# A change to a kernel

A Trainium2 kernel in raw Bass. Each change is traced through the code before it is run; then its result is given, and at the end why.

## The inputs

From the reference program:

~~~python
kernel_name = 'mk_macaron_d1_jaxref_r8_7181f5'
~~~

The reference program's inputs, by name, type and shape:

~~~text
L0_attn_x: float32 [8, 512, 128]
L0_attn_W_q: float32 [128, 128]
L0_attn_W_k: float32 [128, 128]
L0_attn_W_v: float32 [128, 128]
L0_attn_W_o: float32 [128, 128]
L0_ffn_ln1_g: float32 [128]
L0_ffn_ln1_b: float32 [128]
L0_ffn_Wqkv: float32 [128, 384]
L0_ffn_bqkv: float32 [384]
L0_ffn_Wo: float32 [128, 128]
L0_ffn_bo: float32 [128]
L0_ffn_ln2_g: float32 [128]
L0_ffn_ln2_b: float32 [128]
L0_ffn_gate_w: float32 [128, 8]
L0_ffn_W1: float32 [8, 128, 512]
L0_ffn_b1: float32 [8, 512]
L0_ffn_W2: float32 [8, 512, 128]
L0_ffn_b2: float32 [8, 128]
L0_ffn_rW1: float32 [128, 512]
L0_ffn_rb1: float32 [512]
L0_ffn_rW2: float32 [512, 128]
L0_ffn_rb2: float32 [128]
L0_ffn_coef_w: float32 [128, 2]
L0_ffn_coef_b: float32 [2]
~~~

## The kernel

This version passes the check below. Parts that the changes do not touch are left out, as marked.

~~~python
from contextlib import ExitStack
import concourse.bass as bass
from concourse import mybir
F32 = mybir.dt.float32
BF16 = mybir.dt.bfloat16
I32 = mybir.dt.int32
U32 = mybir.dt.uint32
ALU = mybir.AluOpType
ACT = mybir.ActivationFunctionType
AX = mybir.AxisListType
P = 128
BATCH, SEQ, D = 8, 512, 128
HEADS, DH = 16, 8
TOKENS = BATCH * SEQ
TILES = TOKENS // P
TPB = SEQ // P
EXPERTS, FFN = 8, 512
FC = FFN // P
PARTS = 3
EPS = 1e-5
SCALE = float(DH) ** -0.5
Q_SLOTS = [(0, 3), (0, 2), (0, 1)]
K_SLOTS = [0, 0, 0, 1, 1, 2]
SLOT_ROWS = DH * len(K_SLOTS)
MAX_ROW = 96
VW = DH + 1
HALF = HEADS // 2
ROWS = 256
SLOTS = TOKENS // ROWS + EXPERTS - 1
# ... lines 30 to 32 left out
PACK = B2_AT + D
def guard_first(r):
    return not (isinstance(r, int) and r <= 1)
def bcast_free(ap, n):
    return ap.unsqueeze(2).to_broadcast([ap.shape[0], ap.shape[1], n])
class Core:
    def __init__(self, nc, ctx, args):
        def sb(name, shape, dt=F32):
            return ctx.enter_context(nc.sbuf_tensor(name, shape, dt))
# ... lines 42 to 65 left out
        def dram(name, shape, dt):
            return nc.dram_tensor(name, shape, dt).ap()
# ... lines 68 to 75 left out
    def sem(self, name):
        self.sems.append(self.nc.alloc_semaphore(name))
        return self.sems[-1]
    def end_layer(self):
        self.nc.clear_and_free_semaphores(self.sems)
        self.nc.all_engine_barrier()
        self.sems = []
def setup(k):
    nc, a = k.nc, k.a
    with ExitStack() as ctx:
# ... lines 86 to 89 left out
        zero = ctx.enter_context(nc.sbuf_tensor("zero", [P, ROWS], F32))
# ... lines 91 to 103 left out
        def _(sp):
            for dst, src in loads:
                sp.dma_start(dst, src).then_inc(loaded, 16)
            sp.wait_ge(zeroed, 2)
            sp.dma_start(k.sorted_dram.rearrange("(a p r) d -> p a (r d)", p=P, r=2),
                         zero[:].unsqueeze(1).to_broadcast([P, SLOTS, ROWS])).then_inc(rows_zeroed, 16)
            sp.wait_ge(loaded, 16 * len(loads))
            sp.wait_ge(rows_zeroed, 16)
        @block.gpsimd
        def _(pool):
            pool.memset(k.ident[:], 0.0).then_inc(filled, 1)
            pool.wait_ge(filled, 1)
            pool.affine_select(out=k.ident[:], in_=k.ident[:], compare_op=ALU.not_equal, fill=1.0,
                               base=0, pattern=[[-1, P]], channel_multiplier=1).then_inc(filled, 1)
            pool.wait_ge(filled, 2)
        @block.vector
        def _(dve):
            dve.memset(k.ones_row[:], 1.0).then_inc(zeroed, 1)
            dve.memset(zero[:], 0.0).then_inc(zeroed, 1)
            for t in (*k.q_stack, *k.k_stack):
                dve.memset(t[:], 0.0).then_inc(zeroed, 1)
            dve.wait_ge(zeroed, 6)
            for t in k.k_stack:
                dve.memset(t[MAX_ROW:MAX_ROW + PARTS, :, :], 1.0).then_inc(zeroed, 1)
            dve.wait_ge(loaded, 16 * len(loads))
            dve.tensor_copy(k.before_ones[:], k.marks[:, 0]).then_inc(zeroed, 1)
            dve.tensor_copy(k.all_ones[:], k.marks[:, 1]).then_inc(zeroed, 1)
            dve.wait_ge(zeroed, 10)
def layernorm(k, src, dst, name):
    nc = k.nc
    C = 4
    TC = TILES // C
    with ExitStack() as ctx:
        def sb(n, shape):
            return ctx.enter_context(nc.sbuf_tensor(f"{name}_{n}", shape, F32))
# ... lines 139 to 145 left out
        def _(act):
            for c in range(C):
                act.wait_ge(centered, c + 1)
                if c >= 2:
                    act.wait_ge(summed, c - 1)
                act.activation(square[:, c % 2], dst[:, c * TC:(c + 1) * TC, :],
                               ACT.Square).then_inc(squared, 1)
            act.wait_ge(summed, C + 1)
            act.activation(sd[:], var[:], ACT.Sqrt).then_inc(rooted, 1)
        @block.vector
        def _(dve):
            n = 0
            for c in range(C):
                dve.tensor_reduce(total[:, c * TC:(c + 1) * TC], src[:, c * TC:(c + 1) * TC, :],
                                  AX.X, ALU.add).then_inc(done, 1)
            n += C
            dve.wait_ge(done, n)
            dve.tensor_scalar(total[:], total[:], -1.0 / D, None, ALU.mult).then_inc(done, 1)
            n += 1
            dve.wait_ge(done, n)
            for c in range(C):
                s = slice(c * TC, (c + 1) * TC)
                dve.tensor_tensor(dst[:, s, :], src[:, s, :], bcast_free(total[:, s], D),
                                  ALU.add).then_inc(centered, 1)
            for c in range(C):
                dve.wait_ge(squared, c + 1)
                dve.tensor_reduce(var[:, c * TC:(c + 1) * TC], square[:, c % 2], AX.X,
                                  ALU.add).then_inc(summed, 1)
            dve.wait_ge(summed, C)
            dve.tensor_scalar(var[:], var[:], 1.0 / D, EPS, ALU.mult, ALU.add).then_inc(summed, 1)
            dve.wait_ge(summed, C + 1)
            dve.wait_ge(rooted, 1)
            dve.reciprocal(r[:], sd[:]).then_inc(done, 1)
            for out, x0, x1 in ((t, r, r), (t, t, var)):
                n += 1
                dve.wait_ge(done, n)
                dve.tensor_tensor(out[:], x0[:], x1[:], ALU.mult).then_inc(done, 1)
            n += 1
            dve.wait_ge(done, n)
            dve.tensor_scalar(t[:], t[:], -0.5, 1.5, ALU.mult, ALU.add).then_inc(done, 1)
            n += 1
            dve.wait_ge(done, n)
            dve.tensor_tensor(r[:], r[:], t[:], ALU.mult).then_inc(done, 1)
            n += 1
            dve.wait_ge(done, n)
            dve.wait_ge(centered, C)
            for c in range(C):
                s = slice(c * TC, (c + 1) * TC)
                dve.tensor_tensor(dst[:, s, :], dst[:, s, :], bcast_free(r[:, s], D),
                                  ALU.mult).then_inc(done, 1)
            dve.wait_ge(done, n + C)
def to_features(k, src, gain, bias, name):
    nc = k.nc
    with ExitStack() as ctx:
        ps = ctx.enter_context(nc.psum_tensor(f"{name}_ps", [P, BATCH, SEQ], F32))
# ... lines 201 to 204 left out
        def _(pe):
            for t in range(TILES):
                last = pe.transpose(ps[:, t // TPB, (t % TPB) * P:(t % TPB + 1) * P], src[:, t, :],
                                    k.ident[:])
                if t % TPB == TPB - 1:
                    last.then_inc(turned, 1)
        @block.scalar
        def _(act):
            for b in range(0, BATCH, 2):
                act.wait_ge(turned, b + 1)
                act.activation(k.x_feat[:, b * SEQ:(b + 1) * SEQ], ps[:, b], ACT.Identity,
                               scale=gain, bias=bias).then_inc(moved, 1)
        @block.vector
        def _(dve):
            for b in range(1, BATCH, 2):
                dve.wait_ge(turned, b + 1)
                dve.tensor_scalar(k.x_feat[:, b * SEQ:(b + 1) * SEQ], ps[:, b], gain, bias,
                                  ALU.mult, ALU.add).then_inc(moved, 1)
            dve.wait_ge(moved, BATCH)
def project(k, rope, name):
    nc = k.nc
    RING = 3
    with ExitStack() as ctx:
        def sb(n, shape, dt=F32):
            return ctx.enter_context(nc.sbuf_tensor(f"{name}_{n}", shape, dt))
        def sem(n):
            return k.sem(f"{name}_{n}")
        ps = ctx.enter_context(nc.psum_tensor(f"{name}_ps", [P, RING, 2, SEQ], F32))
        ps_v = ctx.enter_context(nc.psum_tensor(f"{name}_psv", [P, 2, SEQ], F32))
# ... lines 234 to 248 left out
        def _(sp):
            if rope:
                sp.dma_start(table[:], k.a["rope"].rearrange("s p t -> p s t")).then_inc(t_loaded, 16)
                sp.wait_ge(t_loaded, 16)
            for n, (b, s) in enumerate(items):
                sp.wait_ge(third, n + 1)
                for i in range(PARTS):
                    sp.dma_start((k.q_dram, k.k_dram)[s][b, :, i],
                                 part[:, n % 2, i, :]).then_inc(stored[n % 2], 16)
                if s == 1:
                    sp.wait_ge(v_moved, b + 1)
                    sp.dma_start(k.v_dram[b], v_out[:, b % 2].rearrange("p t h w -> p (t h w)")
                                 ).then_inc(v_stored[b % 2], 16)
            for i in range(2):
                sp.wait_ge(stored[i], 16 * PARTS * BATCH)
                sp.wait_ge(v_stored[i], 16 * BATCH // 2)
        @block.tensor
        def _(pe):
            for n, (b, s) in enumerate(items):
                x = k.x_feat[:, b * SEQ:(b + 1) * SEQ]
                if n >= RING:
                    pe.wait_ge(taken, n - RING + 1)
                if rope:
                    pe.matmul(ps[:, n % RING, 0], k.a_w[:, 2 * s, :], x, start=True, stop=True)
                    pe.matmul(ps[:, n % RING, 1], k.a_w[:, 2 * s + 1, :], x, start=True,
                              stop=True).then_inc(projected, 1)
                else:
                    pe.matmul(ps[:, n % RING, 0], k.w_qkv[:, s * D:(s + 1) * D], x, start=True,
                              stop=True).then_inc(projected, 1)
                if s == 0:
                    if b >= 2:
                        pe.wait_ge(v_moved, b - 1)
                    for t in range(TPB):
                        out = ps_v[:, b % 2, t * P:(t + 1) * P]
                        xt = x[:, t * P:(t + 1) * P]
                        if rope:
                            last = pe.matmul(out, xt, k.a_w[:, 4, :], start=True, stop=True)
                        else:
                            pe.matmul(out, xt, k.w_qkv[:, 2 * D:], start=True, stop=False)
                            last = pe.matmul(out, k.ones_row[:], k.b_v[:], start=False, stop=True)
                    last.then_inc(v_done, 1)
        @block.scalar
        def _(act):
            def v_move(b):
                act.wait_ge(v_done, b + 1)
                act.wait_ge(v_ones, 1)
                if b >= 2:
                    act.wait_ge(v_stored[b % 2], 16 * (b // 2))
                act.copy(v_out[:, b % 2, :, :, 0:DH],
                         ps_v[:, b % 2].rearrange("p (t h d) -> p t h d", t=TPB, d=DH)
                         ).then_inc(v_moved, 1)
            def make_whole(n):
                act.wait_ge(projected, n + 1)
                if n >= 2:
                    act.wait_ge(less1, n - 1)
                act.activation(full[:, n % 2], ps[:, n % RING, 0], ACT.Identity,
                               bias=k.b_qk[:, n % 2:n % 2 + 1]).then_inc(taken, 1)
            for n, (b, s) in enumerate(items):
                if not rope:
                    make_whole(n)
                    act.wait_ge(taken, n + 1)
                else:
                    act.wait_ge(whole, n + 1)
                if n >= 2:
                    act.wait_ge(stored[n % 2], 16 * PARTS * (n // 2))
                act.copy(part[:, n % 2, 0, :], full[:, n % 2]).then_inc(first, 1)
                if s == 0:
                    v_move(b)
                act.wait_ge(less1, n + 1)
                act.copy(part[:, n % 2, 1, :], rest[:, n % 2]).then_inc(second, 1)
        @block.vector
        def _(dve):
            dve.memset(v_out[:, :, :, :, DH:], 1.0).then_inc(v_ones, 1)
            if rope:
                dve.wait_ge(t_loaded, 16)
            for n in range(len(items)):
                if rope:
                    dve.wait_ge(projected, n + 1)
                    if n >= 2:
                        dve.wait_ge(whole, n - 1)
                    dve.tensor_tensor(turn[:, n % 2, 0], ps[:, n % RING, 0], table[:, 0],
                                      ALU.mult).then_inc(rotated, 1)
                    dve.tensor_tensor(turn[:, n % 2, 1], ps[:, n % RING, 1], table[:, 1],
                                      ALU.mult).then_inc(taken, 1)
                dve.wait_ge(first, n + 1)
                if n >= 2:
                    dve.wait_ge(third, n - 1)
                dve.tensor_tensor(rest[:, n % 2], full[:, n % 2], part[:, n % 2, 0, :],
                                  ALU.subtract).then_inc(less1, 1)
        @block.gpsimd
        def _(pool):
            for n in range(len(items)):
                if rope:
                    pool.wait_ge(rotated, n + 1)
                    pool.wait_ge(taken, n + 1)
                    if n >= 2:
                        pool.wait_ge(less1, n - 1)
                    pool.tensor_tensor(full[:, n % 2], turn[:, n % 2, 0], turn[:, n % 2, 1],
                                       ALU.add).then_inc(whole, 1)
                pool.wait_ge(second, n + 1)
                pool.tensor_tensor(part[:, n % 2, 2, :], rest[:, n % 2], part[:, n % 2, 1, :],
                                   ALU.subtract).then_inc(third, 1)
def attend(k, name):
    nc = k.nc
    UNITS = 2 * HEADS
    GROUPS = HEADS // 4
    MAXES = HEADS * TPB
    HM = MAXES // 2
    RING = 3
    TURN = (HM + TPB, MAXES + 1)
    LOADS = len(Q_SLOTS) + len(K_SLOTS)
    with ExitStack() as ctx:
        def sb(n, shape, dt=F32):
            return ctx.enter_context(nc.sbuf_tensor(f"{name}_{n}", shape, dt))
        def pb(n, shape):
            return ctx.enter_context(nc.psum_tensor(f"{name}_{n}", shape, F32))
        def sem(n):
            return k.sem(f"{name}_{n}")
        ps_q = pb("ps_q", [P, RING, SEQ])
        ps_k = pb("ps_k", [P, 2, 2, SEQ])
        ps_o = pb("ps_o", [P, SEQ])
        probs = sb("probs", [P, 8, 2, SEQ])
        v_sb = [sb(f"v{i}", [P, TPB, HEADS, VW]) for i in range(2)]
# ... lines 372 to 375 left out
        maxes = sb("maxes", [P, MAXES])
# ... lines 377 to 380 left out
        v_loaded, o_zeroed = map(sem, ("v_loaded", "o_zeroed"))
        q_scored, q_maxed = map(sem, ("q_scored", "q_maxed"))
        m_turned, m_moved, m_first, m_less, m_second, m_split = map(sem, (
            "m_turned", "m_moved", "m_first", "m_less", "m_second", "m_split"))
        m_loaded = [sem("m_loaded0"), sem("m_loaded1")]
        k_scored, exp_done, pv_done, o_moved = map(sem, ("k_scored", "exp_done", "pv_done", "o_moved"))
        o_stored, n_loaded, d_loaded, d_inverted, d_stored, d_spread, o_divided = map(sem, (
            "o_stored", "n_loaded", "d_loaded", "d_inverted", "d_stored", "d_spread", "o_divided"))
        block = ctx.enter_context(nc.Block())
        def rounds(eng, one):
            one(0, 0, True, False)
            one(1, 1, True, True)
            with eng.Fori(1, BATCH // 2 - 1) as i:
                one(2 * i, 0, True, True)
                one(2 * i + 1, 1, True, True)
            one(BATCH - 2, 0, True, True)
            one(BATCH - 1, 1, True, True)
            one(BATCH, 0, False, True)
        def load_stack(sp, b, par, half):
            h = slice(half * HALF, (half + 1) * HALF)
            row = 0
            for p0, np_ in Q_SLOTS:
                sp.dma_start(k.q_stack[par][row:row + np_ * DH, h, :],
                             k.q_dram[b, h, p0:p0 + np_].rearrange("h i d t -> (i d) h t")
                             ).then_inc(loaded[half], 16)
                row += np_ * DH
            for s, p0 in enumerate(K_SLOTS):
                sp.dma_start(k.k_stack[par][s * DH:(s + 1) * DH, h, :],
                             k.k_dram[b, h, p0].rearrange("h d t -> d h t")
                             ).then_inc(loaded[half], 16)
        def load_max(sp, b, par, half):
            sp.wait_ge(m_split, 2 * b + half + 1)
            for i in range(PARTS):
                sp.dma_start(k.q_stack[par][MAX_ROW + i:MAX_ROW + i + 1, half * HALF:(half + 1) * HALF, :],
                             m_part[:, half, i, :]).then_inc(m_loaded[half], 16)
        o_rows = k.o_dram.rearrange("(g c) (j t) -> j g c t", g=4, j=GROUPS)
        def regroup(sp, count):
            sp.wait_ge(o_moved, GROUPS * count)
            sp.dma_start(k.o_dram, o_sb[:].rearrange("p j t -> p (j t)")).then_inc(o_stored, 16)
            sp.wait_ge(o_stored, 16 * count)
            for j in range(GROUPS):
                sp.dma_start(den[32 * j:32 * j + 32, :],
                             o_rows[j, :, DH, :].rearrange("g (c t) -> g c t", c=DH)
                             ).then_inc(d_loaded, 16)
                sp.dma_start(o_num[32 * j:32 * j + 32, :], o_rows[j, :, 0:DH, :]).then_inc(n_loaded, 16)
        def spread(sp, count):
            sp.wait_ge(d_inverted, count)
            sp.dma_start(k.d_dram.rearrange("h (c t) -> (h c) t", c=DH), den[:]).then_inc(d_stored, 16)
            sp.wait_ge(d_stored, 16 * count)
            sp.dma_start(o_den[:], k.d_dram.unsqueeze(1).to_broadcast([HEADS, DH, SEQ])
                         ).then_inc(d_spread, 16)
        @block.sync
        def _(sp):
            load_stack(sp, 0, 0, 0)
            load_stack(sp, 0, 0, 1)
            def one(r, par, pass1, pass2):
                if pass2:
                    load_max(sp, r - 1, 1 - par, 1)
                if pass1:
                    if pass2:
                        sp.wait_ge(v_loaded, 16 * r)
                        sp.wait_ge(pv_done, 8 * r - 8)
                    sp.dma_start(v_sb[par][:].rearrange("p t h w -> p (t h w)"),
                                 k.v_dram[r]).then_inc(v_loaded, 16)
                if guard_first(r):
                    spread(sp, r - 1)
                last = isinstance(r, int) and r >= BATCH - 1
                if not last:
                    if pass2:
                        sp.wait_ge(k_scored, UNITS * r - UNITS + UNITS // 2)
                    else:
                        sp.wait_ge(loaded[0], 16 * LOADS)
                    load_stack(sp, r + 1, 1 - par, 0)
                if pass1:
                    load_max(sp, r, par, 0)
                if not last:
                    if pass2:
                        sp.wait_ge(k_scored, UNITS * r)
                    else:
                        sp.wait_ge(loaded[1], 16 * LOADS)
                    load_stack(sp, r + 1, 1 - par, 1)
                if pass2:
                    regroup(sp, r)
            rounds(sp, one)
            spread(sp, BATCH)
        @block.tensor
        def _(pe):
            def await_slot(r, u, later):
                if u < RING and not later:
                    return
                before = u - RING
                if before % (MAXES + 2) in TURN:
                    pe.wait_ge(m_moved, 2 * r + (1 if before == TURN[0] else 0))
                else:
                    pe.wait_ge(q_maxed, MAXES * r + before + 1 - (before > TURN[0]) + (before < 0))
            def score_queries(r, par, n, later):
                h, t = n // TPB, n % TPB
                u = n + (n >= TURN[0])
                if n == 0:
                    pe.wait_ge(loaded[0], 16 * LOADS * (r + 1))
                if n == HM:
                    pe.wait_ge(loaded[1], 16 * LOADS * (r + 1))
                await_slot(r, u, later)
                pe.matmul(ps_q[:, u % RING], k.q_stack[par][0:MAX_ROW, h, t * P:(t + 1) * P],
                          k.k_stack[par][0:MAX_ROW, h, :], start=True, stop=True).then_inc(q_scored, 1)
            def turn_maxes(r, half, later):
                u = TURN[half]
                await_slot(r, u, later)
                pe.wait_ge(q_maxed, MAXES * r + HM * (half + 1))
                pe.transpose(ps_q[0:HM, u % RING, 0:P], maxes[:, half * HM:(half + 1) * HM],
                             k.ident[:]).then_inc(m_turned, 1)
            def score_keys(r, par, w):
                b2 = r - 1
                j, half, g = w // 8, w % 8 // 4, w % 4
                head = 4 * j + g
                if w == 0:
                    pe.wait_ge(m_loaded[0], 16 * PARTS * r)
                if w == UNITS // 2:
                    pe.wait_ge(m_loaded[1], 16 * PARTS * r)
                if w >= 2 or guard_first(r):
                    pe.wait_ge(exp_done, UNITS * b2 + w - 1)
                for i in range(2):
                    kt = 2 * half + i
                    last = pe.matmul(ps_k[:, w % 2, i], k.k_stack[1 - par][:, head, kt * P:(kt + 1) * P],
                                     k.q_stack[1 - par][:, head, :], start=True, stop=True)
                last.then_inc(k_scored, 1)
            def apply_v(r, par, v, i):
                b2 = r - 1
                j, half = v // 2, v % 2
                if i == 0:
                    pe.wait_ge(exp_done, UNITS * b2 + 4 * v + 4)
                    if v == 0:
                        pe.wait_ge(o_zeroed, 1)
                        pe.wait_ge(v_loaded, 16 * r)
                    if half == 0 and (j > 0 or guard_first(r)):
                        pe.wait_ge(o_moved, GROUPS * b2 + j)
                for g in range(4):
                    last = pe.matmul(
                        ps_o[32 * g:32 * g + VW, :], v_sb[1 - par][:, 2 * half + i, 4 * j + g, :],
                        probs[:, 4 * half + g, i, :], start=(half == 0 and i == 0),
                        stop=(half == 1 and i == 1), tile_position=(0, 32 * g))
                if i == 1:
                    last.then_inc(pv_done, 1)
            def one(r, par, pass1, pass2):
                for h in range(HEADS):
                    for w in (2 * h, 2 * h + 1):
                        if pass2:
                            score_keys(r, par, w)
                        if pass1:
                            score_queries(r, par, 2 * w, pass2)
                            score_queries(r, par, 2 * w + 1, pass2)
                        if pass2 and w >= 4:
                            if w % 2 == 0:
                                apply_v(r, par, w // 4 - 1, w % 4 // 2)
                    if pass1 and h == HALF:
                        turn_maxes(r, 0, pass2)
                if pass2:
                    apply_v(r, par, 7, 0)
                    apply_v(r, par, 7, 1)
                if pass1:
                    turn_maxes(r, 1, pass2)
            rounds(pe, one)
        @block.vector
        def _(dve):
            dve.memset(ps_o[:], 0.0).then_inc(o_zeroed, 1)
            def invert(count):
                dve.wait_ge(d_loaded, 16 * GROUPS * count)
                dve.reciprocal(den[:], den[:]).then_inc(d_inverted, 1)
            def one(r, par, pass1, pass2):
                for n in range(MAXES):
                    if pass1:
                        dve.wait_ge(q_scored, MAXES * r + n + 1)
                        dve.tensor_reduce(maxes[:, n:n + 1], ps_q[:, (n + (n >= TURN[0])) % RING], AX.X,
                                          ALU.max).then_inc(q_maxed, 1)
                    if guard_first(r) and n == 12:
                        invert(r - 1)
            rounds(dve, one)
            invert(BATCH)
        @block.scalar
        def _(act):
            def move_o(r, j):
                b2 = r - 1
                act.wait_ge(pv_done, 8 * b2 + 2 * j + 2)
                if j == 0 and guard_first(r):
                    act.wait_ge(o_divided, b2)
                act.copy(o_sb[:, j, :], ps_o[:]).then_inc(o_moved, 1)
            def move_max(r, half, later):
                act.wait_ge(m_turned, 2 * r + half + 1)
                if half or later:
                    act.wait_ge(m_split, 2 * r + half)
                act.mul(m_row[:], ps_q[0:HM, TURN[half] % RING, 0:P], -1.0).then_inc(m_first, 1)
                if later:
                    act.wait_ge(m_loaded[half], 16 * PARTS * r)
                act.wait_ge(m_first, 2 * r + half + 1)
                act.mul(m_part[:, half, 0, :], ps_q[0:HM, TURN[half] % RING, 0:P],
                        -1.0).then_inc(m_moved, 1)
            def one(r, par, pass1, pass2):
                for h in range(HEADS):
                    if pass2:
                        b2 = r - 1
                        for w in (2 * h, 2 * h + 1):
                            act.wait_ge(k_scored, UNITS * b2 + w + 1)
                            if w % 4 == 0 and (w >= 8 or guard_first(r)):
                                act.wait_ge(pv_done, 8 * b2 + w // 4 - 1)
                            act.activation(probs[:, w % 8], ps_k[:, w % 2], ACT.Exp,
                                           scale=SCALE).then_inc(exp_done, 1)
                        if h % 4 == 1 and h >= 5:
                            move_o(r, h // 4 - 1)
                    if pass1 and h == HALF + 1:
                        move_max(r, 0, pass2)
                if pass2:
                    move_o(r, GROUPS - 1)
                if pass1:
                    move_max(r, 1, pass2)
            rounds(act, one)
        @block.gpsimd
        def _(pool):
            def split(r, half):
                idx = 2 * r + half
                pool.wait_ge(m_moved, idx + 1)
                pool.tensor_tensor(m_rest[:], m_row[:], m_part[:, half, 0, :],
                                   ALU.subtract).then_inc(m_less, 1)
                pool.tensor_tensor(m_part[:, half, 1, :], m_row[:], m_part[:, half, 0, :],
                                   ALU.subtract).then_inc(m_second, 1)
                pool.wait_ge(m_less, idx + 1)
                pool.wait_ge(m_second, idx + 1)
                pool.tensor_tensor(m_part[:, half, 2, :], m_rest[:], m_part[:, half, 1, :],
                                   ALU.subtract).then_inc(m_split, 1)
            def divide(count):
                pool.wait_ge(n_loaded, 16 * GROUPS * count)
                pool.wait_ge(d_spread, 16 * count)
                pool.tensor_tensor(k.x_feat[:, bass.ds((count - 1) * SEQ, SEQ)], o_num[:], o_den[:],
                                   ALU.mult).then_inc(o_divided, 1)
            def one(r, par, pass1, pass2):
                if guard_first(r):
                    divide(r - 1)
                if pass1:
                    split(r, 0)
                    split(r, 1)
            rounds(pool, one)
            divide(BATCH)
            pool.wait_ge(o_divided, BATCH)
def output(k, w, bias, dst, name):
    nc = k.nc
    with ExitStack() as ctx:
        ps = ctx.enter_context(nc.psum_tensor(f"{name}_ps", [P, BATCH, SEQ], F32))
        multiplied = k.sem(f"{name}_multiplied")
        added = k.sem(f"{name}_added")
        block = ctx.enter_context(nc.Block())
        @block.tensor
        def _(pe):
            for t in range(TILES):
                out = ps[:, t // TPB, (t % TPB) * P:(t % TPB + 1) * P]
                last = pe.matmul(out, k.x_feat[:, t * P:(t + 1) * P], w, start=True, stop=bias is None)
                if bias is not None:
                    last = pe.matmul(out, k.ones_row[:], bias, start=False, stop=True)
                if t % TPB == TPB - 1:
                    last.then_inc(multiplied, 1)
        @block.vector
        def _(dve):
            for b in range(BATCH):
                d = dst[:, b * TPB:(b + 1) * TPB, :].rearrange("p t d -> p (t d)")
                dve.wait_ge(multiplied, b + 1)
                dve.tensor_tensor(d, d, ps[:, b], ALU.add).then_inc(added, 1)
            dve.wait_ge(added, BATCH)
def mixture(k, z, name):
    nc = k.nc
    E = EXPERTS
    R = ROWS // P
    W_RING = 4
    STEP = 4
    with ExitStack() as ctx:
        def sb(n, shape, dt=F32):
            return ctx.enter_context(nc.sbuf_tensor(f"{name}_{n}", shape, dt))
        def sem(n):
            return k.sem(f"{name}_{n}")
        ps_l = ctx.enter_context(nc.psum_tensor(f"{name}_psl", [P, 2, SEQ], F32))
        ps_h = ctx.enter_context(nc.psum_tensor(f"{name}_psh", [P, FC, SEQ], F32))
        ps_y = ctx.enter_context(nc.psum_tensor(f"{name}_psy", [P, 2, SEQ], F32))
# ... lines 660 to 695 left out
        SOFT = [(0, slice(0, E)), (1, slice(E, E + 2))]
        def w1_of(pack, c):
            return pack[:, c * P:(c + 1) * P]
        def w2_of(pack, c):
            return pack[:, W2_AT + c * D:W2_AT + (c + 1) * D]
        def b1_of(pack, c):
            return pack[:, B1_AT + c:B1_AT + c + 1]
        def over_slots(eng, one, first):
# ... lines 704 to 709 left out
            for n in range(turns * STEP, SLOTS):
                one(n, n % STEP)
        def over_batches(eng, one, between=None):
            one(0, 0)
            if between:
# ... lines 715 to 720 left out
        def _(sp):
            sp.dma_start(res[:], k.a["mlp"][E]).then_inc(res_loaded, 16)
            def fetch_weights(n, s):
                e = sp.value_load(tile_expert[0:1, bass.ds(n, 1)], min_val=0, max_val=E - 1)
                sp.dma_start(weights[:, s, :], k.a["mlp"][bass.ds(e, 1)].rearrange("e p f -> (e p) f")
                             ).then_inc(in_loaded[s], 16)
            def fetch_rows(n, s):
                sp.dma_start(rows_in[:, s], k.sorted_dram[bass.ds(n * ROWS, ROWS), :].rearrange(
                    "(p r) d -> p r d", r=R)).then_inc(in_loaded[s], 16)
            def save_rows(n, s):
                sp.dma_start(k.done_dram[bass.ds(n * ROWS, ROWS), :].rearrange(
                    "(p r) d -> p r d", r=R), rows_out[:, s]).then_inc(out_stored[s], 16)
            sp.wait_ge(routed, 2)
            for n in range(W_RING - 1):
                fetch_weights(n, n)
            sp.wait_ge(scattered, 16 * TILES)
            for n in range(W_RING - 1):
                fetch_rows(n, n)
            def one(n, s):
                before = (s - 1) % W_RING
                if not isinstance(n, int) or n >= 1:
                    sp.wait_ge(out_moved, n)
                if not isinstance(n, int) or n + W_RING - 1 < SLOTS:
                    fetch_weights(n + W_RING - 1, before)
                    fetch_rows(n + W_RING - 1, before)
                if not isinstance(n, int) or n >= 1:
                    save_rows(n - 1, before)
            over_slots(sp, one, 0)
            sp.wait_ge(out_moved, SLOTS)
            save_rows(SLOTS - 1, (SLOTS - 1) % W_RING)
        @block.tensor
        def _(pe):
            for t in range(TILES):
                last = pe.matmul(ps_l[:, 0, t * (E + 2):(t + 1) * (E + 2)], k.x_feat[:, t * P:(t + 1) * P],
                                 k.gate_w[:], start=True, stop=True)
            last.then_inc(logits, 1)
            def res_up(b):
                for c in range(FC):
                    if not isinstance(b, int) or b >= 1:
                        pe.wait_ge(r_gelu, FC * b - FC + c + 1)
                    pe.matmul(ps_h[:, c], w1_of(res, c), k.x_feat[:, bass.ds(b * SEQ, SEQ)],
                              start=True, stop=True).then_inc(r_up, 1)
            def res_down(b, par):
                pe.wait_ge(r_gelu, FC * b + FC)
                if not isinstance(b, int) or b >= 2:
                    pe.wait_ge(r_added, TPB * b - TPB)
                for t in range(TPB):
                    for c in range(FC):
                        last = pe.matmul(ps_y[:, par, t * P:(t + 1) * P], hidden[:, par, c, t * P:(t + 1) * P],
                                         w2_of(res, c), start=(c == 0), stop=(c == FC - 1))
                last.then_inc(r_down, 1)
            def count():
                pe.wait_ge(picked, 1)
                every = pick16[:].rearrange("p t e -> p (t e)")
                pe.matmul(ps_l[:, 1, 0:TILES * E], k.before_ones[:], every, start=True, stop=True)
                pe.matmul(ps_l[:, 1, TILES * E:], k.all_ones[:], every, start=True,
                          stop=True).then_inc(counted, 1)
# ... lines 778 to 824 left out
            def n_turn(n, s):
                return (n - s) // STEP
            def one(n, s):
                if not isinstance(n, int) or n + 1 < SLOTS:
                    turn(n + 1, (s + 1) % STEP)
                go_up(n, s)
                if not isinstance(n, int) or n >= 1:
                    go_down(n - 1, (s - 1) % STEP)
# ... lines 833 to 837 left out
        def _(act):
            act.wait_ge(step, 5)
            act.activation(prob[:], logit[:], ACT.Exp).then_inc(exped, 1)
            act.wait_ge(res_loaded, 16)
            def res_one(b, par):
                if not isinstance(b, int) or b >= 2:
                    act.wait_ge(r_down, b - 1)
                for c in range(FC):
                    act.wait_ge(r_up, FC * b + c + 1)
                    act.activation(hidden[:, par, c, :], ps_h[:, c], ACT.Gelu,
                                   bias=b1_of(res, c)).then_inc(r_gelu, 1)
            over_batches(act, res_one)
            act.wait_ge(r_down, BATCH)
            def one(n, s):
                if not isinstance(n, int) or n >= 2:
                    act.wait_ge(down, n - 1)
                for c in range(FC):
                    at = FC * (s % 2) + c
                    if c % 2 == 0:
                        act.wait_ge(up, FC // 2 * n + c // 2 + 1)
                    act.activation(hidden[:, s % 2, c, 0:ROWS],
                                   ps_h[:, at // 2, at % 2 * ROWS:(at % 2 + 1) * ROWS], ACT.Gelu,
                                   bias=b1_of(weights[:, s], c)).then_inc(gelu, 1)
            over_slots(act, one, 0)
# ... lines 862 to 864 left out
            def link(ins):
                nonlocal n
                n += 1
                ins.then_inc(step, 1)
                dve.wait_ge(step, n)
# ... lines 870 to 935 left out
            def move_feat(n, s):
                dve.wait_ge(turned, n + 1)
                if not isinstance(n, int) or n >= 2:
                    dve.wait_ge(up, FC // 2 * (n - 1))
                dve.tensor_scalar(feat[:, s % 2, :], ps_l[:, s % 2, 0:ROWS], k.ln[:, 2:3], k.ln[:, 3:4],
                                  ALU.mult, ALU.add).then_inc(moved, 1)
# ... lines 942 to 948 left out
            def one(n, s):
                if not isinstance(n, int) or n + 1 < SLOTS:
                    move_feat(n + 1, (s + 1) % STEP)
                if not isinstance(n, int) or n >= 1:
                    move_out(n - 1, (s - 1) % STEP)
# ... lines 954 to 970 left out
        def _(pool):
            pool.wait_ge(res_loaded, 16)
            pool.wait_ge(res_ready, 1)
            for i in range(2):
                s = slice(i * TILES // 2, (i + 1) * TILES // 2)
                if i:
                    pool.wait_ge(r_based, i)
                pool.tensor_tensor(res_bias[:], res[:, B2_AT:].unsqueeze(1).to_broadcast([P, TILES // 2, D]),
                                   bcast_free(w_res[:, s], D), ALU.mult).then_inc(r_bias, 1)
                pool.wait_ge(r_bias, i + 1)
                pool.tensor_tensor(k.y_tok[:, s, :], k.y_tok[:, s, :], res_bias[:],
                                   ALU.add).then_inc(r_based, 1)
            pool.wait_ge(routed, 3)
            for t in range(TILES):
                pool.indirect_dma_start(k.sorted_dram, bass.IndirectOffsetOnAxis(position[:, t:t + 1], 0),
                                        z[:, t, :], None).then_inc(scattered, 16)
            pool.wait_ge(scattered, 16 * TILES)
            for s in range(W_RING):
                pool.wait_ge(out_stored[s], 16 * len(range(s, SLOTS, W_RING)))
            for t in range(TILES):
                pool.indirect_dma_start(gathered[:, t, :], None, k.done_dram,
                                        bass.IndirectOffsetOnAxis(position[:, t:t + 1], 0)
                                        ).then_inc(fetched[t // TPB], 16)
# ... lines 994 to 999 left out
        def _(sp):
            sp.dma_start(out.rearrange("b (t p) d -> p (b t) d", p=P), k.x_tok[:]).then_inc(stored, 16)
            sp.wait_ge(stored, 16)
def ffn_layer(k, name):
    layernorm(k, k.x_tok, k.y_tok, f"{name}_outer")
    with k.nc.sbuf_tensor(f"{name}_z", [P, TILES, D], F32) as z:
# ... lines 1006 to 1010 left out
    with k.nc.sbuf_tensor(f"{name}_z2", [P, TILES, D], F32) as z:
# ... lines 1012 to 1015 left out
def attention_layer(k, name):
    with k.nc.sbuf_tensor(f"{name}_z", [P, TILES, D], F32) as z:
        layernorm(k, k.x_tok, z, f"{name}_ln")
        to_features(k, z, 1.0, 0.0, f"{name}_t")
    project(k, True, f"{name}_proj")
    attend(k, f"{name}_att")
    output(k, k.a_w[:, 5, :], None, k.x_tok, f"{name}_out")
    k.end_layer()
# ... lines 1024 to 1039 left out
    both = np.zeros((2, HEADS, DH // 2, 2, SEQ), np.float32)
# ... lines 1041 to 1045 left out
def marks():
    import numpy as np
    f = np.float32
    return {
        "ones": np.stack([np.triu(np.ones((P, P), f), 1), np.ones((P, P), f)], 1),
        "rank": np.tile(np.arange(EXPERTS, 0, -1, dtype=f), (P, 1)),
        "up_to": np.tile(np.tril(np.ones((EXPERTS, EXPERTS), f)), (P, 1, 1)),
        "row_marks": np.tile(np.arange(0, TOKENS, ROWS, dtype=f), (P, 1)),
        "slot_marks": np.arange(SLOTS, dtype=f).reshape(1, SLOTS),
    }
def kernel(**inputs):
# ... lines 1057 to 1060 left out
    def swapped(w):
        return w.reshape(D // 2, 2, D)[:, ::-1].reshape(D, D)
    def packed(w1, b1, w2, b2):
        return np.concatenate([w1, w2.reshape(FC, P, D).transpose(1, 0, 2).reshape(P, FC * D),
                               b1.reshape(FC, P).T, np.tile(b2, (P, 1))], 1)
    wq, wk = g["attn_W_q"], g["attn_W_k"]
    arrays = {
# ... lines 1068 to 1075 left out
        "gate_b": np.tile(np.concatenate([np.zeros(EXPERTS, np.float32), g["ffn_coef_b"]]), (P, 1)),
# ... lines 1077 to 1083 left out
    for name, a in arrays.items():
        feeds[f"in_{name}"] = np.ascontiguousarray(a)
        args[name] = nc.dram_tensor(f"in_{name}", a.shape, F32, kind="ExternalInput").ap()
    out = nc.dram_tensor("out", (BATCH, SEQ, D), F32, kind="ExternalOutput").ap()
# ... lines 1088 to 1091 left out
~~~

## The check

Each version is built for the chip and then run in the instruction-level simulator with its race detector on. The run must end, and the outputs must be finite and agree with the reference within bounds. A version can fail by a data race, a semaphore race, a deadlock, NaN or inf, wrong values, a read of memory that it has not written, or a refusal by the build. The simulator fills memory that was never written with NaN and refuses most reads of bytes that still belong to an earlier tile.

## Change 1, to the kernel above

~~~diff
--- before.py
+++ after.py
@@ -33,6 +33,8 @@
 PACK = B2_AT + D
 def guard_first(r):
     return not (isinstance(r, int) and r <= 1)
+def last_round(r):
+    return isinstance(r, int) and r >= BATCH - 1
 def bcast_free(ap, n):
     return ap.unsqueeze(2).to_broadcast([ap.shape[0], ap.shape[1], n])
 class Core:
@@ -355,7 +357,9 @@
     MAXES = HEADS * TPB
     HM = MAXES // 2
     RING = 3
-    TURN = (HM + TPB, MAXES + 1)
+    BLOCK_UNITS = MAXES + 2
+    TURN = (HM + TPB + 1, TPB)
+    HQ = SEQ // 2
     LOADS = len(Q_SLOTS) + len(K_SLOTS)
     with ExitStack() as ctx:
         def sb(n, shape, dt=F32):
@@ -384,8 +388,8 @@
             "m_turned", "m_moved", "m_first", "m_less", "m_second", "m_split"))
         m_loaded = [sem("m_loaded0"), sem("m_loaded1")]
         k_scored, exp_done, pv_done, o_moved = map(sem, ("k_scored", "exp_done", "pv_done", "o_moved"))
-        o_stored, n_loaded, d_loaded, d_inverted, d_stored, d_spread, o_divided = map(sem, (
-            "o_stored", "n_loaded", "d_loaded", "d_inverted", "d_stored", "d_spread", "o_divided"))
+        o_stored, n_loaded, d_loaded, d_inverted, d_stored, d_spread, o_free = map(sem, (
+            "o_stored", "n_loaded", "d_loaded", "d_inverted", "d_stored", "d_spread", "o_free"))
         block = ctx.enter_context(nc.Block())
         def rounds(eng, one):
             one(0, 0, True, False)
@@ -396,6 +400,8 @@
             one(BATCH - 2, 0, True, True)
             one(BATCH - 1, 1, True, True)
             one(BATCH, 0, False, True)
+        def unit_of(n):
+            return n + (n >= TPB) + (n >= HM + TPB)
         def load_stack(sp, b, par, half):
             h = slice(half * HALF, (half + 1) * HALF)
             row = 0
@@ -422,6 +428,8 @@
                 sp.dma_start(den[32 * j:32 * j + 32, :],
                              o_rows[j, :, DH, :].rearrange("g (c t) -> g c t", c=DH)
                              ).then_inc(d_loaded, 16)
+            sp.wait_ge(o_free, count)
+            for j in range(GROUPS):
                 sp.dma_start(o_num[32 * j:32 * j + 32, :], o_rows[j, :, 0:DH, :]).then_inc(n_loaded, 16)
         def spread(sp, count):
             sp.wait_ge(d_inverted, count)
@@ -439,13 +447,14 @@
                 if pass1:
                     if pass2:
                         sp.wait_ge(v_loaded, 16 * r)
+                    if guard_first(r):
                         sp.wait_ge(pv_done, 8 * r - 8)
                     sp.dma_start(v_sb[par][:].rearrange("p t h w -> p (t h w)"),
                                  k.v_dram[r]).then_inc(v_loaded, 16)
                 if guard_first(r):
+                    regroup(sp, r - 1)
                     spread(sp, r - 1)
-                last = isinstance(r, int) and r >= BATCH - 1
-                if not last:
+                if not last_round(r):
                     if pass2:
                         sp.wait_ge(k_scored, UNITS * r - UNITS + UNITS // 2)
                     else:
@@ -453,29 +462,31 @@
                     load_stack(sp, r + 1, 1 - par, 0)
                 if pass1:
                     load_max(sp, r, par, 0)
-                if not last:
+                if not last_round(r):
                     if pass2:
                         sp.wait_ge(k_scored, UNITS * r)
                     else:
                         sp.wait_ge(loaded[1], 16 * LOADS)
                     load_stack(sp, r + 1, 1 - par, 1)
-                if pass2:
-                    regroup(sp, r)
             rounds(sp, one)
+            regroup(sp, BATCH)
             spread(sp, BATCH)
         @block.tensor
         def _(pe):
             def await_slot(r, u, later):
-                if u < RING and not later:
-                    return
                 before = u - RING
-                if before % (MAXES + 2) in TURN:
-                    pe.wait_ge(m_moved, 2 * r + (1 if before == TURN[0] else 0))
-                else:
-                    pe.wait_ge(q_maxed, MAXES * r + before + 1 - (before > TURN[0]) + (before < 0))
+                if before == TURN[1] and not later:
+                    before -= RING
+                if before == TURN[0]:
+                    pe.wait_ge(m_moved, 2 * r + 1)
+                elif before == TURN[1]:
+                    pe.wait_ge(m_moved, 2 * r)
+                elif before >= 0 or later:
+                    n = before - (before > TURN[1]) - (before > TURN[0])
+                    pe.wait_ge(q_maxed, MAXES * r + n + 1)
             def score_queries(r, par, n, later):
                 h, t = n // TPB, n % TPB
-                u = n + (n >= TURN[0])
+                u = unit_of(n)
                 if n == 0:
                     pe.wait_ge(loaded[0], 16 * LOADS * (r + 1))
                 if n == HM:
@@ -483,11 +494,9 @@
                 await_slot(r, u, later)
                 pe.matmul(ps_q[:, u % RING], k.q_stack[par][0:MAX_ROW, h, t * P:(t + 1) * P],
                           k.k_stack[par][0:MAX_ROW, h, :], start=True, stop=True).then_inc(q_scored, 1)
-            def turn_maxes(r, half, later):
-                u = TURN[half]
-                await_slot(r, u, later)
-                pe.wait_ge(q_maxed, MAXES * r + HM * (half + 1))
-                pe.transpose(ps_q[0:HM, u % RING, 0:P], maxes[:, half * HM:(half + 1) * HM],
+            def turn_maxes(count, half, more):
+                pe.wait_ge(q_maxed, MAXES * count - (0 if half else HM) + (2 if more else 0))
+                pe.transpose(ps_q[0:HM, TURN[half] % RING, 0:P], maxes[:, half * HM:(half + 1) * HM],
                              k.ident[:]).then_inc(m_turned, 1)
             def score_keys(r, par, w):
                 b2 = r - 1
@@ -504,42 +513,43 @@
                     last = pe.matmul(ps_k[:, w % 2, i], k.k_stack[1 - par][:, head, kt * P:(kt + 1) * P],
                                      k.q_stack[1 - par][:, head, :], start=True, stop=True)
                 last.then_inc(k_scored, 1)
-            def apply_v(r, par, v, i):
-                b2 = r - 1
+            def apply_v(b2, v_par, v, quarter, later):
                 j, half = v // 2, v % 2
-                if i == 0:
+                i, q = quarter // 2, slice(quarter % 2 * HQ, (quarter % 2 + 1) * HQ)
+                if quarter == 0:
                     pe.wait_ge(exp_done, UNITS * b2 + 4 * v + 4)
                     if v == 0:
                         pe.wait_ge(o_zeroed, 1)
-                        pe.wait_ge(v_loaded, 16 * r)
-                    if half == 0 and (j > 0 or guard_first(r)):
+                        pe.wait_ge(v_loaded, 16 * b2 + 16)
+                    if half == 0 and (j > 0 or later):
                         pe.wait_ge(o_moved, GROUPS * b2 + j)
                 for g in range(4):
                     last = pe.matmul(
-                        ps_o[32 * g:32 * g + VW, :], v_sb[1 - par][:, 2 * half + i, 4 * j + g, :],
-                        probs[:, 4 * half + g, i, :], start=(half == 0 and i == 0),
-                        stop=(half == 1 and i == 1), tile_position=(0, 32 * g))
-                if i == 1:
+                        ps_o[32 * g:32 * g + VW, q], v_sb[v_par][:, 2 * half + i, 4 * j + g, :],
+                        probs[:, 4 * half + g, i, q],
+                        start=(half == 0 and quarter == 0), stop=(half == 1 and quarter == 3),
+                        tile_position=(0, 32 * g))
+                if quarter == 3:
                     last.then_inc(pv_done, 1)
             def one(r, par, pass1, pass2):
-                for h in range(HEADS):
-                    for w in (2 * h, 2 * h + 1):
-                        if pass2:
-                            score_keys(r, par, w)
-                        if pass1:
-                            score_queries(r, par, 2 * w, pass2)
-                            score_queries(r, par, 2 * w + 1, pass2)
-                        if pass2 and w >= 4:
-                            if w % 2 == 0:
-                                apply_v(r, par, w // 4 - 1, w % 4 // 2)
-                    if pass1 and h == HALF:
-                        turn_maxes(r, 0, pass2)
-                if pass2:
-                    apply_v(r, par, 7, 0)
-                    apply_v(r, par, 7, 1)
-                if pass1:
-                    turn_maxes(r, 1, pass2)
+                for w in range(UNITS):
+                    if pass2:
+                        score_keys(r, par, w)
+                    if pass1:
+                        score_queries(r, par, 2 * w, pass2)
+                    if pass2 and w >= 4:
+                        apply_v(r - 1, 1 - par, w // 4 - 1, w % 4, guard_first(r))
+                    elif guard_first(r):
+                        apply_v(r - 2, par, UNITS // 4 - 1, w, True)
+                    if pass1:
+                        score_queries(r, par, 2 * w + 1, pass2)
+                    if pass2 and w == 1:
+                        turn_maxes(r, 1, pass1)
+                    if pass1 and w == HALF * 2 + 1:
+                        turn_maxes(r + 1, 0, True)
             rounds(pe, one)
+            for quarter in range(4):
+                apply_v(BATCH - 1, 1, UNITS // 4 - 1, quarter, True)
         @block.vector
         def _(dve):
             dve.memset(ps_o[:], 0.0).then_inc(o_zeroed, 1)
@@ -550,53 +560,51 @@
                 for n in range(MAXES):
                     if pass1:
                         dve.wait_ge(q_scored, MAXES * r + n + 1)
-                        dve.tensor_reduce(maxes[:, n:n + 1], ps_q[:, (n + (n >= TURN[0])) % RING], AX.X,
+                        dve.tensor_reduce(maxes[:, n:n + 1], ps_q[:, unit_of(n) % RING], AX.X,
                                           ALU.max).then_inc(q_maxed, 1)
-                    if guard_first(r) and n == 12:
+                    if guard_first(r) and n == 24:
                         invert(r - 1)
             rounds(dve, one)
             invert(BATCH)
         @block.scalar
         def _(act):
-            def move_o(r, j):
-                b2 = r - 1
+            def move_o(b2, j, later):
                 act.wait_ge(pv_done, 8 * b2 + 2 * j + 2)
-                if j == 0 and guard_first(r):
-                    act.wait_ge(o_divided, b2)
+                if j == 0 and later:
+                    act.wait_ge(o_stored, 16 * b2)
                 act.copy(o_sb[:, j, :], ps_o[:]).then_inc(o_moved, 1)
-            def move_max(r, half, later):
-                act.wait_ge(m_turned, 2 * r + half + 1)
-                if half or later:
-                    act.wait_ge(m_split, 2 * r + half)
+            def move_max(idx, half, later):
+                act.wait_ge(m_turned, idx + 1)
+                if half or later is not None:
+                    act.wait_ge(m_split, idx)
                 act.mul(m_row[:], ps_q[0:HM, TURN[half] % RING, 0:P], -1.0).then_inc(m_first, 1)
-                if later:
-                    act.wait_ge(m_loaded[half], 16 * PARTS * r)
-                act.wait_ge(m_first, 2 * r + half + 1)
+                if later is not None:
+                    act.wait_ge(m_loaded[half], 16 * PARTS * later)
+                act.wait_ge(m_first, idx + 1)
                 act.mul(m_part[:, half, 0, :], ps_q[0:HM, TURN[half] % RING, 0:P],
                         -1.0).then_inc(m_moved, 1)
             def one(r, par, pass1, pass2):
-                for h in range(HEADS):
+                for w in range(UNITS):
                     if pass2:
                         b2 = r - 1
-                        for w in (2 * h, 2 * h + 1):
-                            act.wait_ge(k_scored, UNITS * b2 + w + 1)
-                            if w % 4 == 0 and (w >= 8 or guard_first(r)):
-                                act.wait_ge(pv_done, 8 * b2 + w // 4 - 1)
-                            act.activation(probs[:, w % 8], ps_k[:, w % 2], ACT.Exp,
-                                           scale=SCALE).then_inc(exp_done, 1)
-                        if h % 4 == 1 and h >= 5:
-                            move_o(r, h // 4 - 1)
-                    if pass1 and h == HALF + 1:
-                        move_max(r, 0, pass2)
-                if pass2:
-                    move_o(r, GROUPS - 1)
-                if pass1:
-                    move_max(r, 1, pass2)
+                        act.wait_ge(k_scored, UNITS * b2 + w + 1)
+                        if w % 4 == 0 and (w >= 8 or guard_first(r)):
+                            act.wait_ge(pv_done, 8 * b2 + w // 4 - 1)
+                        act.activation(probs[:, w % 8], ps_k[:, w % 2], ACT.Exp,
+                                       scale=SCALE).then_inc(exp_done, 1)
+                        if w == 1:
+                            move_max(2 * r - 1, 1, r - 1 if guard_first(r) else None)
+                        if w % 8 == 3 and w > 8:
+                            move_o(b2, w // 8 - 1, guard_first(r))
+                        elif w == 3 and guard_first(r):
+                            move_o(r - 2, GROUPS - 1, True)
+                    if pass1 and w == HALF * 2 + 2:
+                        move_max(2 * r, 0, r if pass2 else None)
             rounds(act, one)
+            move_o(BATCH - 1, GROUPS - 1, True)
         @block.gpsimd
         def _(pool):
-            def split(r, half):
-                idx = 2 * r + half
+            def split(idx, half):
                 pool.wait_ge(m_moved, idx + 1)
                 pool.tensor_tensor(m_rest[:], m_row[:], m_part[:, half, 0, :],
                                    ALU.subtract).then_inc(m_less, 1)
@@ -610,16 +618,18 @@
                 pool.wait_ge(n_loaded, 16 * GROUPS * count)
                 pool.wait_ge(d_spread, 16 * count)
                 pool.tensor_tensor(k.x_feat[:, bass.ds((count - 1) * SEQ, SEQ)], o_num[:], o_den[:],
-                                   ALU.mult).then_inc(o_divided, 1)
+                                   ALU.mult).then_inc(o_free, 1)
             def one(r, par, pass1, pass2):
+                if pass2:
+                    split(2 * r - 1, 1)
                 if guard_first(r):
                     divide(r - 1)
                 if pass1:
-                    split(r, 0)
-                    split(r, 1)
+                    split(2 * r, 0)
+            pool.sem_inc(o_free, 1)
             rounds(pool, one)
             divide(BATCH)
-            pool.wait_ge(o_divided, BATCH)
+            pool.wait_ge(o_free, BATCH + 1)
 def output(k, w, bias, dst, name):
     nc = k.nc
     with ExitStack() as ctx:
~~~

### Trace

1. The hunks in order:
   - `last_round` is new.
   - `BLOCK_UNITS` (unused) and `HQ` are new. `TURN` becomes (37, 4), with MAXES=64, HM=32, TPB=4. This moves the transpose slots in `ps_q`.
   - `o_divided` becomes `o_free`.
   - `unit_of` is new.
   - `regroup` waits `o_free` between the `den` loads and the `o_num` loads.
   - SP: the `pv_done` wait falls under `guard_first`. `regroup(r-1)` moves into the next round, and `regroup(BATCH)` goes to the tail.
   - PE: `await_slot`, `turn_maxes` and `apply_v` are rewritten. `apply_v` works in quarters of 256 columns of `ps_o`. The batch's last `v` runs in the next round.
   - DVE: slots come from `unit_of`, and the inversion moves to n=24.
   - ACT: `move_o` waits `o_stored` instead of `o_divided`. `move_max` half 1 moves to the next round.
   - Pool: `split` is reordered. `pool.sem_inc(o_free, 1)` is added.

2. Ring slots. `n + (n >= TPB) + (n >= HM + TPB)` sends n=0..3 to units 0..3, n=4..35 to 5..36 and n=36..63 to 38..65. Units 4 and 37 are the transposes, and 66 is a multiple of 3, so slots line up across rounds.
   - For u=0, later, `before` is -3 and the wait is `q_maxed` >= 64r-2. The previous unit 63 is n=61, whose count is 64(r-1)+62. That agrees.
   - For u=7, later, the wait is `m_moved` >= 2r, the move of idx 2r-1.
   - For u=7 in round 0, unit 4 is empty, `before` drops to 1 and the wait is `q_maxed` >= 2. That agrees.
   - For u=40, the wait is `m_moved` >= 2r+1.
   - For u=38, `before` is 35, n=34, and the count is 64r+35.

3. Transposes.
   - Half 1 comes at w=1, after n=3 is issued. `MAXES * count + 2` waits for n=1, which is unit 1 in slot 1, the same slot as unit 4. It reads `maxes` 32..63, which round r rewrites only after n=32 is scored, later in PE order. MATMULs complete in order.
   - Half 0 comes at w=17, after n=35. The wait is 64r+34, so n=33 (unit 34, slot 1) has been read.
   - In round 8 the wait is 512, so everything has been reduced. No fault here.

4. `move_max` counts. Half 1 in round r has idx 2r-1 and waits `m_split` >= 2r-1 and `m_loaded[1]` >= 48(r-1). Round 1 passes None, since no earlier half-1 load exists. Half 0 waits `m_split` >= 2r and `m_loaded[0]` >= 48r. SP's `load_max(r-1, .., 1)` waits 2r, which split 2r-1 delivers. All match.

5. Do the quarters of `apply_v` accumulate correctly? Only half 0, quarter 0 carries `start`. The Trainium skill states that the first matmul clears the written bits of the whole bank in the quadrants it writes, and a later matmul without the flag overwrites where a bit is clear. Quarter 1 touches columns 256..511, whose bits are clear, so it overwrites. Quarters 2 and 3 and the whole of half 1 then add. The values are right.

6. Reuse of `probs`, `ps_o` and `v_sb`.
   - Exp w=0 waits `pv_done` >= 8b2-1, which is v=6 of the batch before. Exp w=4 waits 8b2, which is v=7, run on PE at w=0..3.
   - `apply_v` v=0 at w=4 waits `o_moved` >= 4b2. ACT supplies it at w=3 through `move_o(r - 2, GROUPS - 1, True)`.
   - Moves j=0,1,2 come at w=11,19,27 and need `pv_done` 8b2+2, +4 and +6, issued by the same w on PE.
   - The `v_sb[par]` load waits 8r-8, so batch r-2 is finished.

7. Is there a cycle? In round r:
   - SP needs `m_split` 2r (ACT w=1, then the Pool's first split), `pv_done` 8r-8 (PE w=3) and `o_moved` 4(r-1) (ACT w=3).
   - The DVE inversion at n=24 needs `d_loaded`, which needs only those.
   - Pool's `divide(r-1)` follows, then split 2r, which waits for ACT w=18.
   - PE's half-1 keys at w=16 need SP's first loads of the round.
   
   Everything advances, so no cycle.

8. `o_free` counts. After the increment of 1 and `divide(1..c-1)` it reads c. `regroup(1)` passes on the standalone increment. `divide(1)` cannot run before, because its `n_loaded` loads come after that wait. The final wait for 9 matches eight divides plus one. Loads into `o_num` and `o_den` for count c follow `divide(c-1)`, so neither SBUF tile is overwritten early.

9. Removed block: `act.wait_ge(o_divided, b2)` before the first `o_sb` copy. It used to protect `o_sb`, and, through `o_moved`, it also put `divide(count-1)` before `regroup(count)`'s `sp.dma_start(k.o_dram, ...)`. The new `o_stored` wait keeps `o_sb` safe. What keeps the `o_dram` write behind the previous `o_num` loads, which read `o_rows[j, :, 0:DH, :]` from the same DRAM? The new `sp.wait_ge(o_free, count)` stands after that write, so it cannot.

10. Middle trip, r=4. SP issues the `o_num` loads in `regroup(3)`, then reaches `load_max(sp, 4, par, 0)`, which waits `m_split` >= 9. Pool does split 8 after `divide(3)`, whose first line waits `n_loaded` >= 64*3. So when `regroup(4)` writes `o_dram` in round 5, those reads are finished. The hidden order holds for rounds 2 to 7.

11. Last trip, r=8, `pass1` False. SP does `load_max(sp, 7, 1, 1)` (needs 16 splits, the last of them ahead of `divide(7)`) and `regroup(7)`, which issues four `o_num` loads. Then comes `spread(7)`, which waits `d_inverted` (it covers only the `den` loads) and `d_stored`. `last_round(8)` skips both `load_stack` calls, and `if pass1:` skips `load_max`. Next is `regroup(8)`: `sp.wait_ge(o_moved, 32)`, then the write of `k.o_dram`.

12. Does `o_moved` 32 imply `n_loaded` 256 by another road? ACT in round 8 waits `k_scored`, `pv_done`, `m_turned`, `m_split` >= 15 (split 14, behind `divide(6)`), `m_loaded[1]`, `m_first` and `o_stored`. PE waits on exp, moves, loads and the DVE's `q_maxed` and `o_zeroed`. DVE's `invert(7)` waits `d_loaded`. None follows `divide(7)`, the only waiter on `n_loaded` 256. Both sides are DMAs on the SP queue, but the Trainium skill's DMA page states that nothing orders DMAs across the 16 engines and that the completion semaphore is the order to rely on. The reads of batch 6's numerators and the write of batch 7's have no wait between them.

13. Weighing. Slots, counts, accumulation and progress all close. The one open pair is `regroup(7)`'s `o_num` loads against `regroup(8)`'s store to `o_dram`. By time the loads come much earlier, so values would probably be right, but an ordering check has no edge between them on any schedule. The first `attend` already meets it. Forecast: a data race in DRAM on `o_dram`, in the tail after round 8.

Verdict before the run: it fails with a data race (chance of passing: 14 in 100).

### Result

The version passed the check.

## Why change 1 passed

A near version failed with a data race:

~~~text
PsumBankConflict: PSUM bank conflict (core 0): PE WRITE(f0_att_ps_q) and the earlier DVE READ(f0_att_ps_q) both use PSUM bank 1, partitions 0-31, and nothing orders them: the earlier instruction is DVE instruction #112 and engine PE is only synchronized with DVE instructions through #111.
Prior Instruction I-3906 : DVE TensorReduce wait:S[f0_att_q_scored]>=34 out=[dt.float32@f0_att_maxes_set+33:[[64, 128], [1, 1]]] in=[dt.float32@f0_att_ps_q_set+512:[[1536, 128], [1, 512]]] op=AluOpType.max axis=AxisListType.X  update:S[f0_att_q_maxed]++1
[cut]
~~~

From that version to this one:

~~~diff
--- before.py
+++ after.py
@@ -495,6 +495,6 @@
                 pe.matmul(ps_q[:, u % RING], k.q_stack[par][0:MAX_ROW, h, t * P:(t + 1) * P],
                           k.k_stack[par][0:MAX_ROW, h, :], start=True, stop=True).then_inc(q_scored, 1)
-            def turn_maxes(count, half):
-                pe.wait_ge(q_maxed, MAXES * count - (0 if half else HM))
+            def turn_maxes(count, half, more):
+                pe.wait_ge(q_maxed, MAXES * count - (0 if half else HM) + (2 if more else 0))
                 pe.transpose(ps_q[0:HM, TURN[half] % RING, 0:P], maxes[:, half * HM:(half + 1) * HM],
                              k.ident[:]).then_inc(m_turned, 1)
@@ -527,6 +527,7 @@
                     last = pe.matmul(
                         ps_o[32 * g:32 * g + VW, q], v_sb[v_par][:, 2 * half + i, 4 * j + g, :],
-                        probs[:, 4 * half + g, i, q], start=(half == 0 and i == 0),
-                        stop=(half == 1 and i == 1), tile_position=(0, 32 * g))
+                        probs[:, 4 * half + g, i, q],
+                        start=(half == 0 and quarter == 0), stop=(half == 1 and quarter == 3),
+                        tile_position=(0, 32 * g))
                 if quarter == 3:
                     last.then_inc(pv_done, 1)
@@ -544,7 +545,7 @@
                         score_queries(r, par, 2 * w + 1, pass2)
                     if pass2 and w == 1:
-                        turn_maxes(r, 1)
+                        turn_maxes(r, 1, pass1)
                     if pass1 and w == HALF * 2 + 1:
-                        turn_maxes(r + 1, 0)
+                        turn_maxes(r + 1, 0, True)
             rounds(pe, one)
             for quarter in range(4):
~~~

The easiest place to break is the transposes' move into the three-slot `ps_q` ring. `TURN` is now 37 and 4, both slot 1. Before each transpose writes slot 1, the DVE must have reduced the unit already there: unit 34 (n=33) or unit 1 (n=1). The line that ensures this is `pe.wait_ge(q_maxed, MAXES * count - (0 if half else HM) + (2 if more else 0))`.

The near version waited without the last term. In round 0, half 0, that wait was 32. Scoring n=35 (unit 36) had already made PE wait for `q_maxed` 33, so PE was ordered only through n=32. The message matches. The unordered reduce waits `q_scored` >= 34, writes `maxes` column 33 and reads `ps_q` at offset 512, which is slot 1. It is #112, with PE synchronized through #111. The new wait is 34. For half 1 with `pass1` true, the same term adds n=0 and n=1. In round 8 `more` is false, and 512 already covers every reduce.

The deciding rule comes from the message: a PE write and a DVE read of one PSUM bank and the same partitions need an order. The Trainium skill's PSUM page also makes such an overlap a hardware error.

The trace in hindsight. Step 12 went wrong, and step 13 built on it. It asked what follows `n_loaded` and dismissed the SP queue with "nothing orders DMAs across the 16 engines". It did not weigh `sp.wait_ge(d_stored, 16 * count)` in `spread(7)`, which stands between the `o_num` loads and the next `o_dram` store. The store that this wait covers is issued on the same queue after those loads. Its 128 rows very likely spread it over all 16 engines. The Trainium skill's DMA page says that when a later descriptor on one engine's queue completes, earlier ones have finished reading. Reading `o_dram` is all this hazard needs. That the checker uses this order is likely; no message shows it.

The step's count was also wrong: `divide(7)` waits `n_loaded` 448, not 256. The claim of no edge "on any schedule" falls with it. Step 3 closed the real risk with correct numbers.

To carry over. When a removed wait seems to leave a DMA read and a later overwrite of its source unordered, look for a full completion wait on an intervening DMA of the same queue that covers the same engines. It orders the earlier reads.
